# A change to a kernel

A Trainium2 kernel in raw Bass. Each change is traced through the code before it is run; then its result is given, and at the end why.

## The inputs

From the reference program:

~~~python
kernel_name = 'mk_flamingo_gated_d1_seqx_r8_8afc83'
~~~

The reference program's inputs, by name, type and shape:

~~~text
x: float32 [32, 56, 128]
ctx_1024: float32 [32, 1500, 128]
g_xattn: float32 [1]
g_ffn: float32 [1]
L0_xattn_Wq: float32 [128, 128]
L0_xattn_bq: float32 [128]
L0_xattn_Wk: float32 [128, 128]
L0_xattn_bk: float32 [128]
L0_xattn_Wv: float32 [128, 128]
L0_xattn_bv: float32 [128]
L0_xattn_Wo: float32 [128, 128]
L0_xattn_bo: float32 [128]
L0_ffn_router_w: float32 [160, 128]
L0_ffn_expert_bias: float32 [160]
L0_ffn_w_gate: float32 [160, 64, 128]
L0_ffn_w_down: float32 [160, 128, 64]
L0_ffn_w_gate_shared: float32 [64, 128]
L0_ffn_w_down_shared: float32 [128, 64]
~~~

## The kernel

This version passes the check below. Parts that the changes do not touch are left out, as marked.

~~~python
import concourse.bass as bass
from concourse import mybir
from contextlib import ExitStack
def flamingo_gated_block(nc, x, ctx, g_xattn, g_ffn, Wq, bq, Wk, bk, Wv, bv, Wo, bo,
                         router_w, expert_bias, w_gate, w_down, w_gate_shared, w_down_shared, out):
    fp32 = mybir.dt.float32
    fp16 = mybir.dt.float16
    ALU = mybir.AluOpType
    ACT = mybir.ActivationFunctionType
    AX = mybir.AxisListType
    B, T, D = x.shape
    C = ctx.shape[1]
    H = 16
    d = D // H
    E, I, _ = w_gate.shape
# ... lines 16 to 20 left out
    N = B * T
    PT = 2 * T
    NP = B // 2
    HT = H * T
    KT = 12
    KP = C // KT
    NCH = 3
    CK = C // NCH
    TPC = KT // NCH
    MT = HT // 128
    HG = 4
    GC = HT // HG
# ... lines 33 to 36 left out
    NTC = 4
    TC = N // NTC
    PPC = NP // NTC
    EP = E // 2
# ... lines 41 to 51 left out
    LOGITS_AT = {(B + 1, 1): (0, 1), (B + 1, 2): (2, 3)}
    PROB_AT, TOP_AT, COMB_AT = (B + 1, 3), (B + 1, 4), (B + 1, 8)
    COMBT_AT = {(B + 1, 11): 0, (B + 2, 0): 1, (B + 2, 1): 2}
    stk = ExitStack()
    with stk:
        def sb(name, shape, dt=fp32):
            return stk.enter_context(nc.sbuf_tensor(name, shape, dt))
        def sem(name):
            return stk.enter_context(nc.semaphore(name))
# ... lines 61 to 67 stand in the diff
        wqT = sb("wqT", [D, D])
        woT = sb("woT", [D, D])
        wk_hi = sb("wk_hi", [D, D], fp16)
        wk_lo = sb("wk_lo", [D, D], fp16)
        wv_hi = sb("wv_hi", [D, D], fp16)
        wv_lo = sb("wv_lo", [D, D], fp16)
        wo_m = sb("wo_m", [128, 4, D])
# ... lines 75 to 87 left out
        q_hi = sb("q_hi", [D, N], fp16)
        q_lo = sb("q_lo", [D, N], fp16)
        q_stk = sb("q_stk", [128, HG, N], fp16)
        ctx_in = sb("ctx_in", [KP, 2, KT, D])
        ctT = sb("ctT", [D, 2, 2, C], fp16)
        kparts = sb("kparts", [D, 2, 2, C], fp16)
# ... lines 94 to 100 stand in the diff
        p_exp = sb("p_exp", [128, PR, HT])
        o_raw = sb("o_raw", [128, OC])
        rec = sb("rec", [PT, 2, 4])
        rec_wide = sb("rec_wide", [PT, 2, 128])
        o_nrm = sb("o_nrm", [128, 4, 2, T])
        w_in = sb("w_in", [128, WPP, 2, 128])
        w_out = sb("w_out", [128, WPP, 4, 128], fp16)
        w_ring = sb("w_ring", [128, WR, 4, 128], fp16)
# ... lines 109 to 141 left out
        bank = [stk.enter_context(nc.psum_tensor(f"bank{i}", [128, 512], fp32)) for i in range(8)]
        ST = [bank[0], bank[1]]
        SM = [bank[2], bank[3]]
        OB = bank[4]
        PJ = [bank[5], bank[6]]
        EB = bank[7]
        SH = bank[4]
        YB = [bank[0], bank[1], bank[2], bank[3]]
        ZB = [bank[4], bank[5], bank[6], bank[7]]
        TOKB = [PJ[1], PJ[1], PJ[1], bank[2]]
        LGB = [bank[2], bank[3], bank[5], bank[6], bank[3], bank[0]]
        CTB = [bank[2], bank[3], bank[5], bank[6], bank[2], bank[3], bank[1], bank[2]]
        names = """consts weights_in bias_in small_in late_in x_in x_rest wp_tr wp_cp wp_lo
            ln_sub ln_sq ln_var ln_root table_loaded ln_done xn_tr xn_cp bqs_made gates_made bv_made
            q_mm q_hi_done q_lo_done q_rows wo_rows cv_mm constant_made pre_done sh_tr sh_cp sh_lo o_cleared
            t_done ct_hi ct_lo kp_done k_hi_done k_lo_done vp_done v_copied qblk_made qst_made
            sm_done sm_maxed neg_made neg_tr neg_copied st_done exp_done pv_done o_copied den_done rec_done wide_done spread_done
            nrm_done op_done x2_done w_tr w_hi_done w_lo_done
            xf_cp xh_cp xl_cp lg_mm lg_biased prob_done top_done comb_done cb_tr cb_cp c_stored
            z_done s_done h_done hh_done hl_done dn_done y_cp y_tr fin_done stored dve_chain""".split()
        S = {name: sem(name) for name in names}
        (consts, weights_in, bias_in, small_in, late_in, x_in, x_rest, wp_tr, wp_cp, wp_lo,
         ln_sub, ln_sq, ln_var, ln_root, table_loaded, ln_done, xn_tr, xn_cp, bqs_made, gates_made, bv_made,
         q_mm, q_hi_done, q_lo_done, q_rows, wo_rows, cv_mm, constant_made, pre_done, sh_tr, sh_cp, sh_lo, o_cleared,
         t_done, ct_hi, ct_lo, kp_done, k_hi_done, k_lo_done, vp_done, v_copied, qblk_made, qst_made,
         sm_done, sm_maxed, neg_made, neg_tr, neg_copied, st_done, exp_done, pv_done, o_copied, den_done, rec_done, wide_done, spread_done,
         nrm_done, op_done, x2_done, w_tr, w_hi_done, w_lo_done,
         xf_cp, xh_cp, xl_cp, lg_mm, lg_biased, prob_done, top_done, comb_done, cb_tr, cb_cp, c_stored,
         z_done, s_done, h_done, hh_done, hl_done, dn_done, y_cp, y_tr, fin_done, stored, dve_chain) = \
            [S[name] for name in names]
        ctx_here = [sem(f"ctx_here{i}") for i in range(2)]
        kst_here = [sem(f"kst_here{i}") for i in range(2)]
        row_here = [sem(f"row_here{i}") for i in range(2)]
        w_here = [sem(f"w_here{i}") for i in range(WPP)]
# ... lines 176 to 184 stand in the diff
        def num(hu):
            return hu[0] * 2 + hu[1]
        def on(step, n):
            return not isinstance(step[0], int) or 0 <= num(step) - n < B
        def until(eng, s, value):
            if not isinstance(value, int) or value > 0:
                eng.wait_ge(s, value)
        def attention(eng, body, loop_to=B, before={}):
            for s in range(4):
                if s in before:
                    before[s]()
                body((s // 2, s % 2))
            with eng.Fori(2, loop_to // 2) as h:
                body((h, 0))
                body((h, 1))
            for s in range(loop_to, B + 3):
                body((s // 2, s % 2))
        def aside(step, k, *stages):
            for at, stage in stages:
                if isinstance(step[0], int) and (num(step), k) == at:
# ... lines 205 to 211 stand in the diff
        def pj(step, kind, c):
            return PJ[(step[1] + 3 * c + "TKV".index(kind)) % 2]
        def row(ap):
            return ap.rearrange("(a n) -> a n", a=1)
# ... lines 216 to 219 left out
        def _(sp):
            def load_x(p0, p1, here):
                for b in range(2):
                    sp.dma_start(xt[b * T:(b + 1) * T, p0:p1, :],
                                 x.rearrange("(n b) t c -> b t n c", b=2)[b, :, p0:p1, :]).then_inc(here, 16)
# ... lines 225 to 229 left out
            sp.dma_start(ctx_in[:, 0, :, :], ctx[0].rearrange("(p j) c -> p j c", j=KT)).then_inc(ctx_here[0], 16)
            load_x(*REST, x_rest)
            sp.dma_start(bo_b[:, :], row(bo).to_broadcast([PT, D])).then_inc(small_in, 16)
            sp.dma_start(eb_b[:, :], row(expert_bias).to_broadcast([PT, E])).then_inc(small_in, 16)
            for n, g in enumerate((g_xattn, g_ffn)):
                sp.dma_start(g_raw[:, n:n + 1], row(g).to_broadcast([PT, 1])).then_inc(small_in, 16)
            sp.dma_start(ctx_in[:, 1, :, :], ctx[1].rearrange("(p j) c -> p j c", j=KT)).then_inc(ctx_here[1], 16)
# ... lines 237 to 259 stand in the diff
                    read, made = (b - 1) * (2 * KT), b * NCH + NCH
                    if not isinstance(h, int):
                        read, made = sp.to_reg(read), sp.to_reg(made)
# ... lines 263 to 285 stand in the diff
                sp.dma_start(w_ring[:, n, :, :], w_scratch[n]).then_inc(ring_here[n], 16)
            def weights_of(n, q, t0=0, t1=N):
                for a in range(2):
                    src = c_scratch[n:n + 1, a, t0:t1] if isinstance(n, int) else \
                        c_scratch[bass.ds(n, 1)].rearrange("o a t -> o (a t)")[:, a * N:(a + 1) * N]
                    sp.dma_start(c_ring[q][a * I:(a + 1) * I, t0:t1], src.to_broadcast([I, t1 - t0]))\
                      .then_inc(c_here[q], 16)
            for c0, c1 in ((0, NTC - 1), (NTC - 1, NTC)):
# ... lines 294 to 297 left out
                sp.wait_ge(pv_done, B * KT)
                sp.wait_ge(c_stored, 16 * c1)
# ... lines 300 to 310 left out
            for c in range(NTC):
                sp.wait_ge(fin_done, c + 1)
                for b in range(2):
                    sp.dma_start(out.rearrange("(n b) t c -> b t n c", b=2)[b, :, c * PPC:(c + 1) * PPC, :],
                                 xc[b * T:(b + 1) * T, c * PPC:(c + 1) * PPC, :]).then_inc(stored, 16)
            sp.wait_ge(stored, 16 * 2 * NTC)
        @block.gpsimd
        def _(pool):
            made = [0]
            def const(ins):
                made[0] += 1
                ins.then_inc(consts, 1)
                pool.wait_ge(consts, made[0])
# ... lines 324 to 327 left out
            def load_pair(step):
                for _, i in PREP_AT[step[1]]:
# ... lines 330 to 333 left out
                    pool.dma_start(w_in[:, i, 1, :].rearrange("p (e c) -> p e c", e=2),
                                   down_pairs[bass.ds(h * WPP + i, 1)].rearrange("a h e c -> h (a e) c"))\
                        .then_inc(w_here[i], 16)
            load_pair((0, 0))
            const(pool.memset(head_mask[:, :], 1.0))
            const(pool.affine_select(out=head_mask[:, :], in_=head_mask[:, :], compare_op=ALU.is_ge, fill=0.0,
                                     base=0, pattern=[[-d, H]], channel_multiplier=1))
# ... lines 341 to 348 stand in the diff
            assert made[0] == MASKS
            def store_pair(step):
                for _, i in PREP_AT[step[1]]:
                    h = step[0]
                    pool.wait_ge(w_hi_done, h * WPP + (i + 1))
                    pool.wait_ge(w_lo_done, h * WPP + (i + 1))
                    pool.dma_start(w_scratch[bass.ds(h * WPP + i, 1)].rearrange("a p b c -> p (a b) c"), w_out[:, i, :, :])\
                        .then_inc(w_stored[i], 16)
# ... lines 357 to 365 stand in the diff
                pool.wait_ge(ln_sub, 2)
                pool.tensor_tensor(xt[:, :, :], xt[:, :, :], bo_b[:, :].unsqueeze(1).to_broadcast([PT, NP, D]),
                                   ALU.add).then_inc(pre_done, 1)
            pool.wait_ge(q_hi_done, 1)
            def body(step):
                if on(step, 0):
                    h, u = step
                    b = num(step)
                    until(pool, sm_done, (b - 1) * (MT * NCH))
                    pool.tensor_tensor(q_blk[:, u, :, :],
                                       q_hi[:, bass.ds(b * T, T)].unsqueeze(1).to_broadcast([D, H, T]),
                                       head_mask[:, :].unsqueeze(2).to_broadcast([D, H, T]), ALU.mult)\
                        .then_inc(qblk_made, 1)
                if on(step, 1):
                    store_pair(back(step, 1))
                if on(step, -1):
                    load_pair(back(step, -1))
                if on(step, 1):
# ... lines 384 to 395 stand in the diff
                act.wait_ge(ln_sub, n)
                act.activation(sq, xc[:, p0:p1, :], ACT.Square).then_inc(ln_sq, 1)
            def load_root_table(n, sq, some):
                act.activation(sq[:, 0, 0:1], some, ACT.Sqrt).then_inc(table_loaded, 1)
                act.wait_ge(table_loaded, 1 if n == 1 else 2)
            def root(n, p0, p1):
                act.wait_ge(ln_var, n)
                act.activation(stat[:, 3, p0:p1], stat[:, 2, p0:p1], ACT.Sqrt).then_inc(ln_root, 1)
            def query_tokens(c0, c1):
                for c in range(c0, c1):
                    act.wait_ge(xn_tr, c + 1)
                    act.activation(xnT[:, c * TC:(c + 1) * TC], bank[c][:, 0:TC], ACT.Copy).then_inc(xn_cp, 1)
            def queries(c0, c1):
                for c in range(c0, c1):
                    act.wait_ge(q_mm, c + 1)
                    act.activation(q_hi[:, c * TC:(c + 1) * TC], bank[c][:, 0:TC],
                                   ACT.Identity, bias=bqs[:, 0:1], scale=QSCALE).then_inc(q_hi_done, 1)
            act.wait_ge(o_cleared, 2)
            load_root_table(1, sq_first, ones_d[0:PT, 0:1])
            square(1, sq_first, *FIRST)
            for n, w in enumerate((wqT, wk_hi, wv_hi, woT)):
                act.wait_ge(wp_tr, n + 1)
                act.activation(w[:, :], bank[n][:, 0:D], ACT.Copy).then_inc(wp_cp, 1)
# ... lines 419 to 424 left out
            def gates_and_shared():
                act.wait_ge(small_in, 16 * NSMALL)
                act.activation(tg[:, :], g_raw[:, :], ACT.Tanh).then_inc(gates_made, 1)
                act.wait_ge(cv_mm, 1)
                act.wait_ge(sh_tr, 3)
                act.activation(sg[:, 0, :], SH[:, 0:I], ACT.Copy).then_inc(sh_cp, 1)
                act.activation(sd[:, 0, :], SH[0:I, I:I + D], ACT.Copy).then_inc(sh_cp, 1)
                act.activation(rT[:, :], SH[:, I + D:I + D + E], ACT.Copy).then_inc(sh_cp, 1)
                act.wait_ge(consts, V_ONES)
            def body(step):
                for k in range(KT):
                    j, bt, there = tile_at(step, k, 0)
                    for f in range(2):
                        if there:
                            b = num(bt)
                            act.wait_ge(st_done, b * (2 * KT) + (2 * j + f + 1))
# ... lines 441 to 458 left out
            def tokens(c):
                act.wait_ge(xn_tr, NTC + c + 1)
                if c == 0:
                    act.wait_ge(qblk_made, B)
                act.activation(q_hi[:, c * TC:(c + 1) * TC], TOKB[c][:, 0:TC], ACT.Copy).then_inc(xh_cp, 1)
            def sigmoid(n, p0, p1):
                act.wait_ge(lg_biased, (p1 + 2) // 3)
                act.activation(prob[:, p0:p1, :], prob[:, p0:p1, :], ACT.Sigmoid).then_inc(prob_done, 1)
            def weights_out(c):
                if c == 0:
                    act.wait_ge(qst_made, B)
# ... lines 470 to 473 left out
            def values(bt, bank_v, c):
                u = bt[1]
                b = num(bt)
                act.wait_ge(vp_done, b * NCH + (c + 1))
# ... lines 478 to 485 left out
            def expert_weights(step, k):
                h, u = step
                for at, i in PREP_AT[u]:
                    if at == k and on(step, 0):
                        act.wait_ge(w_tr, h * WPP + (i + 1))
                        if not isinstance(h, int) or h > 0:
                            act.wait_ge(w_stored[i], h * 16)
                        act.activation(w_out[:, i, 0:4:2, :], EB[:, 0:256].rearrange("p (a b) -> p a b", a=2),
                                       ACT.Copy).then_inc(w_hi_done, 1)
            def evacuate(step, k):
                if k < 0 and on(step, 2):
                    b = num(back(step, 2))
# ... lines 498 to 504 stand in the diff
                    act.wait_ge(rec_done, b + 1)
                    act.activation(rec_wide[:, :, :].rearrange("p a (s r) -> p a s r", r=32),
                                   rec[:, :, :].unsqueeze(3).to_broadcast([PT, 2, 4, 32]), ACT.Copy)\
                       .then_inc(wide_done, 1)
                if k >= 0 and on(step, 0):
                    h, u = step
                    b = num(step)
                    c = k // TPC
                    if k % TPC == 0:
                        act.wait_ge(t_done, b * NCH + (c + 1))
                        act.activation(ctT[:, u, 0, c * CK:(c + 1) * CK], pj(step, "T", c)[:, 0:CK],
                                       ACT.Copy).then_inc(ct_hi, 1)
                    if k % TPC == 2:
                        act.wait_ge(kp_done, b * NCH + (c + 1))
# ... lines 519 to 525 stand in the diff
            load_root_table(4, sq_late, stat[:, 2, 0:1])
            square(4, sq_late, *LATE)
            root(4, *LATE)
            tokens(NTC - 1)
            sigmoid(2, *LATE)
            for t in range(NTC):
                act.wait_ge(z_done, t + 1)
                act.activation(h_f[0:I, t, :], ZB[t][0:I, 0:TC], ACT.Silu).then_inc(s_done, 1)
# ... lines 534 to 536 left out
            def silu(n, t, first=False):
# ... lines 538 to 541 left out
                act.activation(s_act[:, t % 2, :], ZB[t][:, 0:TC], ACT.Silu).then_inc(s_done, 1)
# ... lines 543 to 560 left out
            for c in range(NTC):
                act.wait_ge(dn_done, EP * NTC + (c + 1))
                act.activation(xnT[:, c * TC:(c + 1) * TC], YB[c][:, 0:TC], ACT.Copy).then_inc(y_cp, 1)
        @block.vector
        def _(dve):
# ... lines 566 to 571 left out
            v.memset(wo_m[:, :, :], 0.0).then_inc(o_cleared, 1)
            v.memset(ones_d[:, :], 1.0).then_inc(o_cleared, 1)
            def centre(p0, p1):
                link(v.reduce_sum(stat[:, 0, p0:p1], xt[:, p0:p1, :], axis=AX.X))
                link(v.tensor_scalar(stat[:, 1, p0:p1], stat[:, 0, p0:p1], -1.0 / D, None, ALU.mult))
                v.tensor_tensor(xc[:, p0:p1, :], xt[:, p0:p1, :],
                                stat[:, 1, p0:p1].unsqueeze(2).to_broadcast([PT, p1 - p0, D]),
                                ALU.add).then_inc(ln_sub, 1)
# ... lines 580 to 584 left out
            def scale(n, p0, p1):
                dve.wait_ge(ln_root, n)
                link(v.reciprocal(stat[:, 4, p0:p1], stat[:, 3, p0:p1]))
                v.tensor_tensor(xc[:, p0:p1, :], xc[:, p0:p1, :],
                                stat[:, 4, p0:p1].unsqueeze(2).to_broadcast([PT, p1 - p0, D]),
                                ALU.mult).then_inc(ln_done, 1)
            def queries(c0, c1):
                for c in range(c0, c1):
                    dve.wait_ge(q_hi_done, c + 1)
                    if c:
                        dve.wait_ge(q_lo_done, c)
                    link(v.tensor_scalar(q_tmp, bank[c][:, 0:TC], QSCALE, bqs[:, 0:1], ALU.mult, ALU.add))
                    v.tensor_tensor(q_lo[:, c * TC:(c + 1) * TC], q_tmp, q_hi[:, c * TC:(c + 1) * TC],
                                    ALU.subtract).then_inc(q_lo_done, 1)
# ... lines 599 to 601 left out
            for n, (lo, hi) in enumerate(((wk_lo, wk_hi), (wv_lo, wv_hi))):
                dve.wait_ge(wp_cp, n + 2)
# ... lines 604 to 608 left out
            dve.wait_ge(o_cleared, 2)
            v.tensor_scalar(bv_rep[:, :], ones_d[:, :], bvc[:, 0:1], None, ALU.mult).then_inc(bv_made, 1)
# ... lines 611 to 613 left out
            def constant_term():
                dve.wait_ge(small_in, 16 * NSMALL)
                dve.wait_ge(cv_mm, 1)
                dve.wait_ge(sh_cp, 3)
                link(v.tensor_tensor(bo_b[:, :], SH[0:PT, I + D + E:I + 2 * D + E], bo_b[:, :], ALU.add))
                dve.wait_ge(gates_made, 1)
                v.tensor_scalar(bo_b[:, :], bo_b[:, :], tg[:, 0:1], None, ALU.mult).then_inc(constant_made, 1)
                v.tensor_tensor(sg[:, 1, :], SH[:, 0:I], sg[:, 0, :], ALU.subtract).then_inc(sh_lo, 1)
                v.tensor_tensor(sd[:, 1, :], SH[0:I, I:I + D], sd[:, 0, :], ALU.subtract).then_inc(sh_lo, 1)
            def maxima(step, i):
                b = num(back(step, 1))
# ... lines 625 to 631 stand in the diff
                    for i in chunks_at(k, 0) if on(step, 1) else []:
                        maxima(step, i)
                    evacuate(step, k - 1)
                    if on(step, 3) and k == LAG:
                        b = num(back(step, 3))
                        dve.wait_ge(pv_done, b * KT + KT)
# ... lines 638 to 642 left out
                    if on(step, 1) and k == NEG_AT - 1:
                        b = num(back(step, 1))
                        dve.wait_ge(sm_maxed, b * (MT * NCH) + MT * NCH)
# ... lines 646 to 648 left out
                    aside(step, k, (CENTRE_REST_AT, centre_rest), (VAR_REST_AT, lambda: variance(2, sq_rest, *REST)),
                          (SCALE_REST_AT, lambda: scale(2, *REST)), (Q_REST_AT, lambda: queries(1, NTC)),
                          (CONSTANT_AT, constant_term),
                          (CENTRE_AT, lambda: centre(*EARLY)), (VAR_AT, lambda: variance(3, sq_early, *EARLY)),
                          (SCALE_AT, lambda: scale(3, *EARLY)),
                          *((at, lambda c=c: tokens(c)) for at, c in TOKENS_AT.items()),
                          *((at, lambda g=g: biased(g)) for at, g in LOGITS_AT.items()),
                          (TOP_AT, lambda: largest(1, *EARLY)), (COMB_AT, lambda: router_weights(*EARLY)))
            def tokens(c):
                if c == 0:
                    dve.wait_ge(q_rows, QROWS)
                dve.wait_ge(xh_cp, c + 1)
                cols = slice(c * TC, (c + 1) * TC)
                v.tensor_copy(xnT[:, cols], TOKB[c][:, 0:TC]).then_inc(xf_cp, 1)
                v.tensor_tensor(q_lo[:, cols], TOKB[c][:, 0:TC], q_hi[:, cols], ALU.subtract).then_inc(xl_cp, 1)
            def biased(groups):
                for q in groups:
# ... lines 666 to 672 stand in the diff
                                    eb_b[:, :].unsqueeze(1).to_broadcast([PT, n, E]), ALU.add).then_inc(lg_biased, 1)
            def largest(g, p0, p1):
                dve.wait_ge(prob_done, g)
                for n in range(p0, p1):
                    v.max(top[:, n, :], prob[:, n, :]).then_inc(top_done, 1)
                for n in range(p0, p1):
                    dve.wait_ge(top_done, 2 * p0 + (n - p0 + 1))
                    v.match_replace(comb[:, n, :], top[:, n, :], prob[:, n, :], 0.0).then_inc(top_done, 1)
            def router_weights(p0, p1):
# ... lines 682 to 685 left out
                dve.wait_ge(top_done, 2 * p1)
# ... lines 687 to 697 left out
            def evacuate(step, k):
                c = k // TPC
                if on(step, 3) and k == OUT_AT and back(step, 3)[1] == 1:
                    h = back(step, 3)[0]
                    dve.wait_ge(op_done, h + 1)
                    if isinstance(h, int) and h == 0:
                        dve.wait_ge(pre_done, 1)
                    v.scalar_tensor_tensor(out=xt[:, bass.ds(h, 1), :], in0=EB[0:PT, 0:D].unsqueeze(1),
                                           scalar=tg[:, 0:1], in1=xt[:, bass.ds(h, 1), :],
                                           op0=ALU.mult, op1=ALU.add).then_inc(x2_done, 1)
                if k >= 0 and on(step, 0):
                    h, u = step
                    b = num(step)
                    if k % TPC == 0:
                        dve.wait_ge(ct_hi, b * NCH + (c + 1))
                        v.tensor_tensor(ctT[:, u, 1, c * CK:(c + 1) * CK], pj(step, "T", c)[:, 0:CK],
                                        ctT[:, u, 0, c * CK:(c + 1) * CK], ALU.subtract).then_inc(ct_lo, 1)
                    if k % TPC == 2:
                        dve.wait_ge(k_hi_done, b * NCH + (c + 1))
                        v.scalar_tensor_tensor(out=kparts[:, u, 1, c * CK:(c + 1) * CK],
                                               in0=pj(step, "K", c)[:, 0:CK], scalar=bkc[:, 0:1],
                                               in1=kparts[:, u, 0, c * CK:(c + 1) * CK],
                                               op0=ALU.add, op1=ALU.subtract).then_inc(k_lo_done, 1)
# ... lines 721 to 725 left out
                if on(step, 3) and k == SPREAD_AT:
# ... lines 727 to 731 left out
                    v.tensor_tensor(o_nrm[:, :, u, :], EB[:, 0:OC].rearrange("p (n t) -> p n t", t=T),
                                    o_raw[:, :].rearrange("p (n t) -> p n t", t=T), ALU.mult).then_inc(nrm_done, 1)
# ... lines 734 to 778 left out
            for c in range(NTC):
                dve.wait_ge(y_tr, c + 1)
                v.scalar_tensor_tensor(out=xc[:, c * PPC:(c + 1) * PPC, :],
                                       in0=bank[4 + c][0:PT, :].rearrange("p (n c) -> p n c", c=D),
                                       scalar=tg[:, 1:2], in1=xt[:, c * PPC:(c + 1) * PPC, :],
                                       op0=ALU.mult, op1=ALU.add).then_inc(fin_done, 1)
        @block.tensor
        def _(pe):
            pe.wait_ge(consts, IDENT)
# ... lines 788 to 790 left out
            def transpose_tokens(c, bank_c):
                for i in range(PPC):
                    last = pe.transpose(bank_c[:, i * PT:(i + 1) * PT], xc[:, c * PPC + i, :], ident[0:PT, 0:PT])
                last.then_inc(xn_tr, 1)
            pe.wait_ge(wp_cp, 4)
# ... lines 796 to 800 left out
            def queries(c0, c1):
                for c in range(c0, c1):
                    pe.wait_ge(xn_cp, c + 1)
                    pe.matmul(bank[c][:, 0:TC], wqT[:, :], xnT[:, c * TC:(c + 1) * TC], start=True, stop=True)\
                      .then_inc(q_mm, 1)
            query_tokens(1, 0, 1)
            queries(0, 1)
            def shared_and_router():
                pe.wait_ge(late_in, 16 * 3)
                pe.transpose(SH[:, 0:I], sh_raw[0:I, 0, :], ident[0:I, 0:I]).then_inc(sh_tr, 1)
                pe.transpose(SH[0:I, I:I + D], sh_raw[:, 1, 0:I], ident[:, :]).then_inc(sh_tr, 1)
                for a in range(2):
                    last = pe.transpose(SH[:, I + D + a * (E // 2):I + D + (a + 1) * (E // 2)], r_raw[:, a, :],
                                        ident[0:E // 2, 0:E // 2])
                last.then_inc(sh_tr, 1)
                pe.wait_ge(bv_made, 1)
                pe.matmul(SH[0:PT, I + D + E:I + 2 * D + E], bv_rep[:, :], woT[:, :], start=True, stop=True)\
                  .then_inc(cv_mm, 1)
                pe.wait_ge(q_hi_done, NTC)
                pe.wait_ge(q_lo_done, NTC)
                pe.wait_ge(consts, MASKS)
            def bank_free():
                pe.wait_ge(consts, K_ONES)
                pe.wait_ge(sh_cp, 3)
                pe.wait_ge(sh_lo, 2)
                pe.wait_ge(constant_made, 1)
                pe.wait_ge(wo_rows, 16 * H)
            def value_product(bt, j):
                h, u = bt
                b = num(bt)
                pe.wait_ge(exp_done, b * (2 * KT) + (2 * j + 2))
                if j % TPC == 0:
                    pe.wait_ge(v_copied, b * NCH + (j // TPC + 1))
                if j == 0:
                    until(pe, o_copied, b)
                for g in range(VG):
                    at, w = (0, VC) if g < 4 else (VC, T)
                    src = VC * g if g < 4 else 4 * VC + T * (g - 4)
                    last = pe.matmul(OB[32 * (g % 4):32 * (g % 4) + 32, at:at + w],
                                     v_sb[0:KP, u, j, g, :], p_exp[0:KP, j % PR, src:src + w],
                                     start=(j == 0 and g < 4), stop=(j == KT - 1), skip_group_check=True)
                last.then_inc(pv_done, 1)
            def scores(bt, j, f):
# ... lines 844 to 880 stand in the diff
                        h, u = step
                        b = num(step)
                        if k % TPC == 0:
                            if c == 0:
                                pe.wait_ge(ctx_here[u], h * 16 + 16)
                            until(pe, k_hi_done, b * NCH + c)
                            until(pe, k_lo_done, b * NCH + c)
                            for i in range(TPC):
                                last = pe.transpose(pj(step, "T", c)[:, i * KP:(i + 1) * KP],
                                                    ctx_in[:, u, c * TPC + i, :], ident[0:KP, 0:KP])
                            last.then_inc(t_done, 1)
                        if k % TPC == 2:
                            pe.wait_ge(ct_lo, b * NCH + (c + 1))
                            until(pe, v_copied, (b - 1) * NCH + c)
                            for i, (w, part) in enumerate(((wk_hi, 0), (wk_lo, 0), (wk_hi, 1))):
                                last = pe.matmul(pj(step, "K", c)[:, 0:CK], w[:, :],
                                                 ctT[:, u, part, c * CK:(c + 1) * CK], start=(i == 0), stop=(i == 2))
                            last.then_inc(kp_done, 1)
                    if on(step, 1) and k % TPC == 3:
                        u = back(step, 1)[1]
                        b = num(back(step, 1))
                        if on(step, 0):
                            pe.wait_ge(ct_lo, (b + 1) * NCH + (c + 1))
                        else:
                            pe.wait_ge(k_lo_done, (b + 1) * NCH)
                            pe.wait_ge(v_copied, b * NCH + c)
                        for i in range(TPC):
                            cols = slice((c * TPC + i) * KP, (c * TPC + i + 1) * KP)
                            for n, (part, w) in enumerate(((0, wv_hi), (0, wv_lo), (1, wv_hi))):
                                last = pe.matmul(pj(step, "V", c)[0:KP, i * D:(i + 1) * D], ctT[:, u, part, cols],
                                                 w[:, :], start=(n == 0), stop=(n == 2))
                        last.then_inc(vp_done, 1)
                    if on(step, 0):
                        h, u = step
                        for n, (at, i) in enumerate(PREP_AT[u]):
                            if at == k:
# ... lines 917 to 920 left out
                                if at > SPREAD_AT and on(step, 3):
                                    pe.wait_ge(nrm_done, num(back(step, 3)) + 1)
                                for a in range(2):
                                    last = pe.transpose(EB[:, a * 128:(a + 1) * 128], w_in[:, i, a, :], ident[:, :])
                                last.then_inc(w_tr, 1)
                    if on(step, 3) and k == DEN_AT:
# ... lines 927 to 930 left out
                        else:
                            pe.wait_ge(neg_copied, min(num(back(step, 1)), B))
# ... lines 933 to 935 left out
                        for a in range(2):
                            last = pe.matmul(EB[0:PT, 4 * a:4 * a + 4], o_raw[:, a * PT:(a + 1) * PT], den_pick[:, :],
                                             start=True, stop=True)
                        last.then_inc(den_done, 1)
                    if on(step, 3) and k == SPREAD_AT:
                        pe.wait_ge(wide_done, num(back(step, 3)) + 1)
                        for a in range(2):
                            last = pe.matmul(EB[:, a * PT:(a + 1) * PT], rec_wide[:, a, :], ident[0:PT, 0:PT],
                                             start=True, stop=True)
                        last.then_inc(spread_done, 1)
                    if on(step, 3) and k == OUT_AT and back(step, 3)[1] == 1:
# ... lines 947 to 950 left out
                        for n in range(4):
                            last = pe.matmul(EB[0:PT, 0:D], o_nrm[:, n, :, :].rearrange("p a t -> p (a t)"),
                                             wo_m[:, n, :], start=(n == 0), stop=(n == 3))
                        last.then_inc(op_done, 1)
                    if on(step, 1) and k == NEG_AT:
# ... lines 956 to 958 left out
                        if on(step, 3):
                            pe.wait_ge(nrm_done, num(back(step, 3)) + 1)
# ... lines 961 to 981 left out
            def logits(groups):
                for q in groups:
# ... lines 984 to 993 left out
                    for i in range(n):
                        last = pe.matmul(LGB[q][0:PT, i * E:(i + 1) * E],
                                         xnT[:, (3 * q + i) * PT:(3 * q + i + 1) * PT], rT[:, :], start=True, stop=True)
                    last.then_inc(lg_mm, 1)
            def weights_out(c):
# ... lines 999 to 1005 left out
                for a in range(2):
                    for i in range(PPC):
                        last = pe.transpose(CTB[2 * c + a][0:EP, i * PT:(i + 1) * PT],
# ... lines 1009 to 1015 left out
            def shared_up(t):
                for i, (a, b) in enumerate(hilo):
                    last = pe.matmul(ZB[t][0:I, 0:TC], sg[:, a, :], xparts[b][:, t * TC:(t + 1) * TC],
                                     start=(i == 0), stop=(i == 2))
                last.then_inc(z_done, 1)
            def up(m, t, q):
                pe.wait_ge(s_done, m - (NTC - 1))
                for j, (a, b) in enumerate(hilo):
                    last = pe.matmul(ZB[t][:, 0:TC], w_ring[:, q, a, :], xparts[b][:, t * TC:(t + 1) * TC],
# ... lines 1025 to 1042 left out
            def down(n, t, q, shared=False, end=False):
                pe.wait_ge(hl_done, n * NTC + (NTC + t + 1))
                for i, (a, b) in enumerate(hilo):
                    rows = slice(0, I if shared else 128)
                    w = sd[:, a, :] if shared else w_ring[:, q, 2 + a, :]
                    last = pe.matmul(YB[t][:, 0:TC], w, hparts[b][rows, t, :], start=(shared and i == 0),
# ... lines 1049 to 1064 left out
            def finish(c):
                pe.wait_ge(y_cp, c + 1)
                for i in range(PPC):
                    last = pe.transpose(bank[4 + c][0:PT, i * D:(i + 1) * D],
# ... lines 1069 to 1097 left out
~~~

## The check

Each version is built for the chip and then run in the instruction-level simulator with its race detector on. The run must end, and the outputs must be finite and agree with the reference within bounds. A version can fail by a data race, a semaphore race, a deadlock, NaN or inf, wrong values, a read of memory that it has not written, or a refusal by the build. The simulator fills memory that was never written with NaN and refuses most reads of bytes that still belong to an earlier tile. The race detector takes semaphore waits and drains, with what follows from them, as order. Queue order serves between TensorE's matmuls and transposes, except in the row-tile case below; on another engine it does not order a compute instruction's write after an earlier compute instruction's read, whatever the distance. It also counts as data races, when nothing orders them, two engines on one PSUM bank and 32-partition quadrant, reads included; two matmuls from different row tiles of one tiling mode into one bank and quadrant; and two Pool instructions in which different Q7 cores both read or both write the same 16 partitions, the cores being counted from each operand's start partition. A wait on an engine's compute instruction covers its earlier compute instructions. Most reads of SBUF or PSUM bytes last written under another tensor's name are refused, padding included.

## Change 1, to the kernel above

~~~diff
--- before.py
+++ after.py
@@ -61,7 +61,9 @@
         ident = sb("ident", [128, 128])
         ident16 = sb("ident16", [128, 128], fp16)
         head_mask = sb("head_mask", [128, H], fp16)
-        stack_mask = sb("stack_mask", [96, HG], fp16)
+        stack_mask = sb("stack_mask", [128, 2], fp16)
+        quad_mask = sb("quad_mask", [128, 4], fp16)
+        oct_mask = sb("oct_mask", [128, 8], fp16)
         den_pick = sb("den_pick", [128, 4])
         ones_d = sb("ones_d", [D, PT])
         w_raw = sb("w_raw", [128, 4, D])
@@ -94,7 +96,7 @@
         k_stk = sb("k_stk", [128, 2, HG, C], fp16)
         v_sb = sb("v_sb", [128, 2, KT, VG, 32])
         q_blk = sb("q_blk", [D, 2, H, T], fp16)
-        q_st = sb("q_st", [128, 2, HG, HG, T], fp16)
+        q_st = sb("q_st", [128, 2, HG, 2, T], fp16)
         part_max = sb("part_max", [128, MT, NCH])
         neg_max = sb("neg_max", [128, MT], fp16)
         neg_row = sb("neg_row", [MT, 128], fp16)
@@ -176,9 +178,17 @@
         w_stored = [sem(f"w_stored{i}") for i in range(WPP)]
         c_here = [sem(f"c_here{i}") for i in range(WR)]
         ring_here = [sem(f"ring_here{i}") for i in range(WR)]
-        IDENT, MASKS, V_ONES, K_ONES = 2, 11, 12, 13
+        IDENT, MASKS, V_ONES, K_ONES = 2, 12, 13, 14
         NSMALL = 4
-        QROWS = 2 * 16 * 3 * HG
+        HR = 16
+        KROWS = 16 * 2 * 3 * HG
+        QFIRST, QROWS = KROWS + 32, 2 * (KROWS + 32)
+        UPPER, LOWER = (64, 128), (0, 64)
+        MAXIMA = []
+        for c in range(NCH):
+            MAXIMA += [(m, c) for n in range(NCH) for m in (NCH + 1 + n, n)]
+            if c < NCH - 1:
+                MAXIMA += [(NCH, c)] if c == 0 else [(NCH, c), (NCH, c + 1)]
         def back(hu, n):
             v = hu[1] - n
             return (hu[0] + v // 2, v % 2)
@@ -205,7 +215,11 @@
                     stage()
         def chunks_at(k, place):
             i = 2 * k + place
-            return [i] if i < MT * NCH else []
+            if k < NCH:
+                return [i]
+            if k == NCH:
+                return [i] if place == 0 else []
+            return [i - 1] if i - 1 < MT * NCH else []
         def tile_at(step, k, late):
             j = k - LAG - late
             return (j, back(step, 2), on(step, 2)) if j >= 0 else (j + KT, back(step, 3), on(step, 3))
@@ -237,23 +251,41 @@
             sp.dma_start(sh_raw[0:I, 0, :], w_gate_shared).then_inc(late_in, 16)
             sp.dma_start(sh_raw[:, 1, 0:I], w_down_shared).then_inc(late_in, 16)
             sp.dma_start(r_raw[:, :, :], router_w.rearrange("(a p) h -> p a h", a=2)).then_inc(late_in, 16)
-            def stack_queries(c0, c1):
+            def stack_queries(c0, c1, parts):
                 sp.wait_ge(q_hi_done, c1)
                 sp.wait_ge(q_lo_done, c1)
                 cols = slice(c0 * TC, c1 * TC)
-                for g in range(HG):
-                    for r, part in enumerate((q_hi, q_lo, q_hi)):
-                        sp.dma_start(q_stk[32 * r:32 * r + 32, g, cols], part[32 * g:32 * g + 32, cols])\
+                for r in parts:
+                    for f in range(2):
+                        for g in range(HG):
+                            p0 = 64 * f + HR * r
+                            sp.dma_start(q_stk[p0:p0 + HR, g, cols],
+                                         (q_hi, q_lo, q_hi)[r][64 * f + HR * g:64 * f + HR * g + HR, cols])\
+                              .then_inc(q_rows, 16)
+                if 2 in parts:
+                    for f in range(2):
+                        p0 = 64 * f + 3 * HR
+                        sp.dma_start(q_stk[p0:p0 + HR, :, cols],
+                                     q_hi[0:HR, cols].unsqueeze(1).to_broadcast([HR, HG, (c1 - c0) * TC]))\
                           .then_inc(q_rows, 16)
-            stack_queries(0, 1)
-            sp.wait_ge(wp_cp, 4)
-            sp.wait_ge(o_cleared, 1)
-            for h in range(H):
-                g, c = (h // 3, h % 3) if h < 12 else (h - 12, 3)
-                p0 = 32 * g + (d * c if c < 3 else 0)
-                sp.dma_start(wo_m[p0:p0 + d, c, :], woT[d * h:d * h + d, :]).then_inc(wo_rows, 16)
-            stack_queries(1, NTC)
+            stack_queries(0, 1, (0, 1, 2))
+            def output_rows():
+                sp.wait_ge(wp_cp, 4)
+                sp.wait_ge(o_cleared, 1)
+                for h in range(H):
+                    g, c = (h // 3, h % 3) if h < 12 else (h - 12, 3)
+                    p0 = 32 * g + (d * c if c < 3 else 0)
+                    sp.dma_start(wo_m[p0:p0 + d, c, :], woT[d * h:d * h + d, :]).then_inc(wo_rows, 16)
+                sp.wait_ge(consts, K_ONES)
+            def load_ctx(step):
+                if on(step, -1) and not (isinstance(step[0], int) and num(step) < 1):
+                    h, u = back(step, -1)
+                    b = num((h, u))
+                    sp.wait_ge(t_done, (b - 1) * NCH)
+                    sp.dma_start(ctx_in[:, u, :, :], ctx[bass.ds(b, 1)].rearrange("a (p j) c -> p (a j) c", j=KT))\
+                      .then_inc(ctx_here[u], 16)
             def body(step):
+                load_ctx(step)
                 if on(step, 1):
                     h, u = back(step, 1)
                     b = num((h, u))
@@ -263,23 +295,25 @@
                     until(sp, st_done, read)
                     sp.wait_ge(k_lo_done, made)
                     for g in range(HG):
-                        for r, part in enumerate((0, 0, 1)):
-                            sp.dma_start(k_stk[32 * r:32 * r + 32, u, g, :], kparts[32 * g:32 * g + 32, u, part, :])\
-                              .then_inc(kst_here[u], 16)
-                if on(step, -1) and not (isinstance(step[0], int) and num(step) < 1):
-                    h, u = back(step, -1)
-                    b = num((h, u))
-                    sp.wait_ge(t_done, (b - 1) * NCH)
-                    sp.dma_start(ctx_in[:, u, :, :], ctx[bass.ds(b, 1)].rearrange("a (p j) c -> p (a j) c", j=KT))\
-                      .then_inc(ctx_here[u], 16)
+                        for f in range(2):
+                            for r, part in enumerate((0, 0, 1)):
+                                p0 = 64 * f + HR * r
+                                sp.dma_start(k_stk[p0:p0 + HR, u, g, :],
+                                             kparts[64 * f + HR * g:64 * f + HR * g + HR, u, part, :])\
+                                  .then_inc(kst_here[u], 16)
+                if isinstance(step[0], int) and 1 <= num(step) < 4:
+                    stack_queries(1, NTC, (num(step) - 1,))
                 if on(step, 1):
                     u = back(step, 1)[1]
                     b = num(back(step, 1))
                     sp.wait_ge(qst_made, b + 1)
                     sp.wait_ge(neg_copied, b + 1)
-                    sp.dma_start(q_st[96:97, u, :, :, :].rearrange("p a b c -> p (a b c)"), neg_row[:, :])\
-                      .then_inc(row_here[u], 16)
-            attention(sp, body, B - 2)
+                    for p0, c0, tiles, cols in ((3 * HR, 0, (0, 3), (0, 128)), (3 * HR, 384, (3, 4), (0, 64)),
+                                                (64 + 3 * HR, 0, (3, 4), (64, 128)), (64 + 3 * HR, 64, (4, 7), (0, 128))):
+                        n = (tiles[1] - tiles[0]) * (cols[1] - cols[0])
+                        sp.dma_start(q_st[p0:p0 + 1, u, :, :, :].rearrange("p a b c -> p (a b c)")[:, c0:c0 + n],
+                                     neg_row[slice(*tiles), slice(*cols)]).then_inc(row_here[u], 16)
+            attention(sp, body, B - 2, {1: output_rows})
             for i in range(WPP):
                 sp.wait_ge(w_stored[i], 16 * (B // 2))
             for n in range(WR):
@@ -341,8 +375,10 @@
             const(pool.affine_select(out=head_mask[:, :], in_=head_mask[:, :], compare_op=ALU.is_ge, fill=0.0,
                                      base=d - 1, pattern=[[d, H]], channel_multiplier=-1))
             const(pool.tensor_copy(ident16[:, :], ident[:, :]))
-            for r in range(3):
-                const(pool.tensor_copy(stack_mask[32 * r:32 * r + 32, :], head_mask[32 * r:32 * r + 32, 4 * r:4 * r + 4]))
+            for f in range(2):
+                const(pool.tensor_copy(oct_mask[64 * f:64 * f + 64, :], head_mask[64 * f:64 * f + 64, 8 * f:8 * f + 8]))
+            const(pool.tensor_tensor(quad_mask[:, :], oct_mask[:, 0:4], oct_mask[:, 4:8], ALU.add))
+            const(pool.tensor_tensor(stack_mask[:, :], quad_mask[:, 0:2], quad_mask[:, 2:4], ALU.add))
             const(pool.memset(den_pick[:, :], 0.0))
             const(pool.affine_select(out=den_pick[:, :], in_=den_pick[:, :], compare_op=ALU.not_equal, fill=1.0,
                                      base=3 * d, pattern=[[32, 4]], channel_multiplier=-1))
@@ -357,9 +393,11 @@
             def ones():
                 const(pool.memset(v_sb[:, :, :, :, :], 1.0))
                 assert made[0] == V_ONES
-                const(pool.memset(k_stk[96:97, :, :, :], 1.0))
+                const(pool.memset(k_stk[:, :, :, :], 1.0))
                 assert made[0] == K_ONES
                 pool.wait_ge(q_hi_done, NTC)
+                pool.wait_ge(q_rows, QFIRST)
+            def all_rows():
                 pool.wait_ge(q_rows, QROWS)
             def add_constant():
                 pool.wait_ge(constant_made, 1)
@@ -384,12 +422,12 @@
                     h, u = back(step, 1)
                     b = num((h, u))
                     until(pool, st_done, (b - 1) * (2 * KT))
-                    for g in range(HG):
-                        last = pool.tensor_tensor(q_st[0:96, u, g, :, :],
-                                                  q_stk[0:96, g, bass.ds(b * T, T)].unsqueeze(1).to_broadcast([96, HG, T]),
-                                                  stack_mask[:, :].unsqueeze(2).to_broadcast([96, HG, T]), ALU.mult)
-                    last.then_inc(qst_made, 1)
-            attention(pool, body, B - 2, {1: ones, 2: add_constant})
+                    rows = 64 + 3 * HR
+                    pool.tensor_tensor(q_st[0:rows, u, :, :, :],
+                                       q_stk[0:rows, :, bass.ds(b * T, T)].unsqueeze(2).to_broadcast([rows, HG, 2, T]),
+                                       stack_mask[0:rows, :].unsqueeze(1).unsqueeze(3)
+                                       .to_broadcast([rows, HG, 2, T]), ALU.mult).then_inc(qst_made, 1)
+            attention(pool, body, B - 2, {1: ones, 2: add_constant, 3: all_rows})
         @block.scalar
         def _(act):
             def square(n, sq, p0, p1):
@@ -498,7 +536,7 @@
                     act.wait_ge(neg_tr, b + 1)
                     if not (isinstance(b, int) and b == 0):
                         hp, up = back(step, 3)
-                        act.wait_ge(row_here[up], hp * 16 + 16)
+                        act.wait_ge(row_here[up], hp * 64 + 64)
                     act.activation(neg_row[:, :], EB[0:MT, 0:64].bitcast(fp16), ACT.Copy).then_inc(neg_copied, 1)
                 if on(step, 3) and k - 1 == DEN_AT:
                     b = num(back(step, 3))
@@ -519,7 +557,7 @@
                         if c == 0:
                             until(act, sm_done, (b - 1) * (MT * NCH))
                             if not isinstance(h, int) or h > 0:
-                                act.wait_ge(kst_here[u], h * (16 * 3 * HG))
+                                act.wait_ge(kst_here[u], h * KROWS)
                         act.activation(kparts[:, u, 0, c * CK:(c + 1) * CK], pj(step, "K", c)[:, 0:CK],
                                        ACT.Identity, bias=bkc[:, 0:1]).then_inc(k_hi_done, 1)
             attention(act, body, B, {1: gates_and_shared})
@@ -625,7 +663,8 @@
                 if i == 0:
                     until(dve, neg_made, b)
                 dve.wait_ge(sm_done, b * (MT * NCH) + (i + 1))
-                v.reduce_max(part_max[:, i // NCH, i % NCH:i % NCH + 1], SM[(back(step, 1)[1] + i) % 2][:, 0:CK],
+                m, c = MAXIMA[i]
+                v.reduce_max(part_max[:, m, c:c + 1], SM[(back(step, 1)[1] + i) % 2][:, 0:CK],
                              axis=AX.X).then_inc(sm_maxed, 1)
             def body(step):
                 for k in range(KT):
@@ -666,7 +705,7 @@
                     n = min(3, NP - 3 * q)
                     if q == 0:
                         for u in range(2):
-                            dve.wait_ge(kst_here[u], (B // 2) * (16 * 3 * HG))
+                            dve.wait_ge(kst_here[u], (B // 2) * KROWS)
                     dve.wait_ge(lg_mm, q + 1)
                     v.tensor_tensor(prob[:, 3 * q:3 * q + n, :],
                                     LGB[q][0:PT, 0:n * E].rearrange("p (n e) -> p n e", e=E),
@@ -844,37 +883,40 @@
                 h, u = bt
                 b = num(bt)
                 if j == 0 and f == 0:
-                    pe.wait_ge(kst_here[u], h * (16 * 3 * HG) + 16 * 3 * HG)
-                    pe.wait_ge(row_here[u], h * 16 + 16)
+                    pe.wait_ge(kst_here[u], h * KROWS + KROWS)
+                    pe.wait_ge(row_here[u], h * 64 + 64)
                 until(pe, exp_done, b * (2 * KT) + (2 * j + f - 1))
-                for g in (2 * f, 2 * f + 1):
-                    last = pe.matmul(ST[f][0:KP, (g % 2) * GC:(g % 2 + 1) * GC],
-                                     k_stk[0:97, u, g, j * KP:(j + 1) * KP],
-                                     q_st[0:97, u, g, :, :].rearrange("p a t -> p (a t)"), start=True, stop=True)
+                rows = slice(64 * f, 64 * f + 3 * HR + 1)
+                for g in range(HG):
+                    last = pe.matmul(ST[f][0:KP, g * 2 * T:(g + 1) * 2 * T],
+                                     k_stk[rows, u, g, j * KP:(j + 1) * KP],
+                                     q_st[rows, u, g, :, :].rearrange("p a t -> p (a t)"), start=True, stop=True)
                 last.then_inc(st_done, 1)
             def maxima(step, i):
                 u = back(step, 1)[1]
                 b = num(back(step, 1))
-                m, c = i // NCH, i % NCH
+                m, c = MAXIMA[i]
                 if i == 0:
                     pe.wait_ge(qblk_made, b + 1)
                     pe.wait_ge(k_hi_done, b * NCH + NCH)
                 until(pe, sm_maxed, b * (MT * NCH) + (i - 1))
-                rows = q_blk[:, u, :, :].rearrange("p a t -> p (a t)")[:, 128 * m:128 * m + 128]
-                pe.matmul(SM[(u + i) % 2][:, 0:CK], rows, kparts[:, u, 0, c * CK:(c + 1) * CK],
+                p0, p1 = LOWER if m < NCH else UPPER if m > NCH else (0, 128)
+                rows = q_blk[p0:p1, u, :, :].rearrange("p a t -> p (a t)")[:, 128 * m:128 * m + 128]
+                pe.matmul(SM[(u + i) % 2][:, 0:CK], rows, kparts[p0:p1, u, 0, c * CK:(c + 1) * CK],
                           start=True, stop=True).then_inc(sm_done, 1)
             def body(step):
                 for k in range(KT):
                     js, bs, scores_there = tile_at(step, k, 0)
                     jv, bv_, values_there = tile_at(step, k, 1)
+                    halves = k % TPC < NCH and on(step, 1)
                     for f in range(2):
+                        for i in chunks_at(k, f) if halves else []:
+                            maxima(step, i)
                         if scores_there:
                             scores(bs, js, f)
-                        for i in chunks_at(k, 0) if f == 0 and on(step, 1) else []:
-                            maxima(step, i)
                     if values_there:
                         value_product(bv_, jv)
-                    for i in chunks_at(k, 1) if on(step, 1) else []:
+                    for i in chunks_at(k, 0) + chunks_at(k, 1) if on(step, 1) and not halves else []:
                         maxima(step, i)
                     c = k // TPC
                     if on(step, 0):
~~~

### Trace

1. The hunks, in order.
- Masks: `stack_mask` becomes [128, 2]; `quad_mask` and `oct_mask` are new.
- `q_st` becomes [128, 2, HG, 2, T].
- Constants: MASKS 12, V_ONES 13, K_ONES 14, KROWS 384, QFIRST 416, QROWS 832, table `MAXIMA`.
- `chunks_at`: one chunk at k=3, later indices shift by one.
- SP: `stack_queries` takes `parts`, uses 16-row pieces and adds two filler DMAs on `q_rows`; `output_rows` moves before step 1 and waits on `consts`; `load_ctx` moves to the top of `body`.
- SP body: 24 `k_stk` DMAs on `kst_here`; the later query stacking is spread over steps 1 to 3; four `neg_row` DMAs on `row_here`.
- Pool: mask construction; `k_stk` memset whole; waits on `q_rows` at QFIRST and QROWS; one `q_st` product on 112 partitions.
- ACT, DVE: `row_here` times 64, `kst_here` times KROWS, `MAXIMA` index.
- PE: scores on 49 rows from partition 0 or 64 into `ST[f]`; maxima on row halves into `SM`; new issue order.

2. Shapes. The `neg_row` tiles run to 7, so MT=7, HT=896, T=56; D=128 gives d=8. One half holds 8·56 = 448 columns. `q_st` shrinks by more than the masks add, so no space sum is needed.

3. `consts`. IDENT is 2, `head_mask` adds three (5), `ident16` 6, two `oct_mask` copies 8, quad and stack 10, `den_pick` 12. The old count 6+3+2 = 11 matches the old MASKS. Each `const` ends in `pool.wait_ge(consts, made[0])`, so the copies starting at partition 64 are ordered against the adds starting at 0. `stack_mask[p, j]` is 1 where (p//8)%2 = j, which selects head 8f+2g+j within a 16-row piece.

4. Is anything read unwritten? Pool reads `q_stk[0:112]`: rows 0–47 and 64–111 come from the three parts, rows 48–63 from the filler. The filler source repeats along a stride-0 dim; the Trainium skill, DMA: Bandwidth & Descriptors, allows a repeating source. PE reads rows 0–48 and 64–112. In `k_stk`, rows 48 and 112 keep the memset 1.0, and `sp.wait_ge(consts, K_ONES)` puts the memset before the first `k_stk` DMA. In `q_st`, rows 48 and 112 are written by DMA after `sp.wait_ge(qst_made, b + 1)`, which follows Pool's `st_done` wait.

5. `neg_row` pieces. Row 48 gets 384 + 64 columns, row 112 gets 64 + 384; both total 448, in `q_blk` column order. Four DMAs give 64 per use, matching `h * 64 + 64`. The `k_stk` DMAs give 4·2·3·16 = 384 = KROWS.

6. `MAXIMA` has 7+8+6 = 21 entries and covers every (m, c). `chunks_at` yields 0–5 for k=0..2, 6 at k=3, 7 and 8 at k=4, 19 and 20 at k=10, nothing at k=11. Tiles m<3 cover heads 0–6 (rows below 64), m>3 heads 9–15 (rows from 72), and m=3 uses all 128 rows. Can two row tiles meet in one `SM` bank? Chunk i=5 (LOWER) and i=7 (UPPER) share a bank. `until(pe, sm_maxed, ... (i - 1))` makes matmul 7 wait for six reductions, reduction 5 included, and reduction 5 waited on `sm_done` for matmul 5. The scores put only rows from partition 0 into `ST[0]` and only rows from 64 into `ST[1]`. Chunk 20 now falls at place 1 of k=10; the DVE lines for place 1 and the value of NEG_AT are left out.

7. Can `all_rows` deadlock? Pool stops before step 3 until `q_rows` reaches 832, which needs SP's step 3. SP there needs `t_done` 9, `k_lo_done` 9 (step 2 work) and `st_done` 24. PE reaches that early in step 3 with `qblk_made` 3, which Pool raises in step 2, and the weight loads and stores that Pool has issued by step 1. No printed wait closes a cycle.

8. `q_rows` counts. `stack_queries(0, 1, (0, 1, 2))` issues 24 + 2 DMAs: 416. Steps 1, 2 and 3 add 128, 128 and 160: 832. The waits at QROWS (Pool, DVE `tokens`) equal the grand total and need every DMA.

9. The wait at 416 is new and intermediate: `pool.wait_ge(q_rows, QFIRST)` in `ones`. Are the step-1 increments ordered after it? SP's waits ahead of `stack_queries(1, NTC, (0,))` are these:
- `consts` ≥ 14, raised by the memset that precedes the Pool wait.
- `wp_cp` 4 and `o_cleared` 1, from the prologue.
- `t_done` ≥ 3 and `k_lo_done` ≥ 3, from step 0 of PE and DVE.
- `st_done`: `read` is −24, so `until` skips it.
- `q_hi_done` and `q_lo_done` ≥ 4. Pool itself waits for `q_hi_done` 4 just before the `q_rows` wait, and PE waits for both in `shared_and_router`.

None of these follows from Pool passing 416, and SP never waits on `q_rows` in the printed lines. `sp.wait_ge(qst_made, b + 1)`, which does follow the Pool wait, stands after the stacking call in the same body, so it only orders the batches of steps 2 and 3.

10. Does the SP queue order the batches? The same DMA page of the Trainium skill states that completion is not FIFO per issuing engine, and that with two DMAs in flight on one semaphore a later one's increments can fill the count of an earlier one. So up to 128 increments of the step-1 batch can stand in for unfinished ones of the first 416. Pool's product for b=0 would then read `q_stk` columns 0–55 before they land. The passing version had a single wait at the total, so this ambiguity comes with the change.

11. Weighing. Counts, masks, layouts and bank use agree in steps 2 to 8. The one fault on printed lines is the wait at QFIRST, which is unordered with the eight DMAs of step 1; the missing order does not depend on the schedule and arises at the start of step 1. A data race on `q_stk` would only follow from it. The unseen DVE placement of chunk 20 lies later, at the end of step 1. The forecast is a semaphore race on `q_rows`.

Verdict before the run: it fails with a semaphore race (chance of passing: 17 in 100).

### Result

The version failed with a semaphore race.

~~~text
SemaphoreRace: SP (I-148) increments semaphore 124:q_rows from 416 to 432 and is not ordered after Pool (I-657)'s wait for it >= 416, which can be met by SP (I-74) (incremented it to 16), SP (I-75) (incremented it to 32), SP (I-76) (incremented it to 48), SP (I-77) (incremented it to 64), SP (I-78) (incremented it to 80), SP (I-79) (incremented it to 96), SP (I-80) (incremented it to 112), SP (I-81) (incremented it to 128), SP (I-82) (incremented it to 144), SP (I-83) (incremented it to 160), SP (I-84) (incremented it to 176), SP (I-85) (incremented it to 192), SP (I-86) (incremented it to 208), SP (I-87) (incremented it to 224), SP (I-88) (incremented it to 240), SP (I-89) (incremented it to 256), SP (I-90) (incremented it to 272), SP (I-91) (incremented it to 288), SP (I-92) (incremented it to 304), SP (I-93) (incremented it to 320), SP (I-94) (incremented it to 336), SP (I-95) (increm
~~~

## Trying a fix

Steps 9 and 10 found this fault. Increment I-148, from 416 to 432, is the first of `stack_queries(1, NTC, (0,))`; Pool I-657 is the `QFIRST` wait in `ones`; I-74 and its successors, where the message is cut, come from the first call. Ordering SP after those counted increments suffices.

~~~diff
--- before.py
+++ after.py
@@ -278,4 +278,5 @@
                     sp.dma_start(wo_m[p0:p0 + d, c, :], woT[d * h:d * h + d, :]).then_inc(wo_rows, 16)
                 sp.wait_ge(consts, K_ONES)
+                sp.wait_ge(q_rows, QFIRST)
             def load_ctx(step):
                 if on(step, -1) and not (isinstance(step[0], int) and num(step) < 1):
~~~

SP reaches 416 from its own first 26 DMAs, before any later one is issued, so all 416 later increments follow those that Pool's wait counted. Totals stay at 832 and no space is added. The new wait needs nothing from Pool, so it closes no cycle. The `ctx_here`, `kst_here` and `row_here` reuses stay ordered in the printed lines. What remains is a hidden fault, such as the left-out DVE placement of chunk 20 or the row-half matmuls. Chance of passing: 77 in 100.

The patched version passed the check.

The patched version passes, which confirms that SP's wait at `QFIRST` in `output_rows` cures the race; it was not run on a chip. It gives up an overlap: SP's step 1, with `load_ctx` and the `k_stk` DMAs, now also waits until the first batch has landed. A wait directly ahead of `stack_queries(1, NTC, (num(step) - 1,))`, or a semaphore of its own for the later batches, would hold back less.

## Why change 1 failed

The rule for a `wait_ge` that counts DMA increments: an increment that the wait did not count must be ordered after that wait, or after the increments that the wait counted. Before the change the printed waits on `q_rows`, Pool's and the one in DVE `tokens`, stood at the grand total, so no increment lay beyond them.

A chip is exposed too: later DMAs' increments can fill the count of earlier ones, so Pool could read stale `q_stk` rows (not run).

The trace in hindsight. Step 9 decided it, with step 10 giving the mechanism and step 8 the counts. One phrase of step 10 is false: the passing version had not "a single wait at the total" but two printed ones, Pool's and the one in DVE `tokens`, both at `QROWS`; the point stands, since neither was intermediate. Step 9 looked for order after Pool's wait; order after the increments which that wait counted would have served as well, and the fix supplies that.

Step 6 left open the DVE lines for place 1 and NEG_AT, step 7 rested on printed waits alone, step 2 on shapes inferred from the `neg_row` pieces. The patched version leaves `MAXIMA`, `chunks_at` and the place of Pool's `all_rows` wait unchanged, so the doubts over chunk 20 and over a deadlock close for the check.

To carry over. When a change adds a wait below a DMA semaphore's final total, list the issuing engine's waits ahead of the next DMA on that semaphore and check that they put that DMA after the new wait, or after all the increments that it counted. If they do neither, the later increments can help to meet it.
